# A change to a kernel

A Trainium2 kernel in raw Bass for eight cores. Each change is traced through the code before it is run; then its result is given, and at the end why.

## The inputs

From the reference program:

~~~python
kernel_name = 'mk_adj_resnorm_d1_adj_r2_81babd'
_drawn_inputs = setup_inputs
def setup_inputs(seed: int=0):
    np.random.seed(seed)
    _w = jnp.asarray
    def _rec_inputs():
        import jax
        import jax.numpy as jnp
        _gk = jax.random.key(seed)
        x = -0.000929 + 1 * jax.random.normal(jax.random.fold_in(_gk, 1), (2048, 256), jnp.float32)
        _w = (1.0 + jnp.arange(2048, dtype=jnp.float32)) ** (-0.5)
        _w = _w / _w.mean()
        _pij = jnp.clip(0.0078125 * _w[:, None] * _w[None, :], 0.0, 1.0)
        _a = jax.random.uniform(jax.random.fold_in(_gk, 2), (2048, 2048)) < _pij
        _af = _a.astype(jnp.float32)
        _af = _af * jax.random.uniform(jax.random.fold_in(_gk, 3), (2048, 2048), jnp.float32, 0.05, 5.22011)
        adj = _af
        return (x, adj)
    x, adj = _rec_inputs()
    def _L0_gnn_setup():
        import jax, jax.numpy as jnp
        import numpy as np
        N = 1024
        HID = 256
        H = 8
        key = jax.random.key(seed)
        ks = jax.random.split(key, 8)
        x = jax.random.normal(ks[0], (N, HID), dtype=jnp.float32)
        sp = jax.random.normal(ks[1], (N, N), dtype=jnp.float32)
        zero_mask = jax.random.uniform(ks[2], (N, N)) < 0.2
        spatial_encoding = jnp.where(zero_mask, 0.0, sp)
        edge_encoding = jax.random.normal(ks[3], (N, N), dtype=jnp.float32)
        s = 1.0 / np.sqrt(HID)
        Wq = jax.random.normal(ks[4], (HID, HID * H), dtype=jnp.float32) * s
        Wk = jax.random.normal(ks[5], (HID, HID * H), dtype=jnp.float32) * s
        Wv = jax.random.normal(ks[6], (HID, HID * H), dtype=jnp.float32) * s
        Wout = jax.random.normal(ks[7], (HID * H, HID), dtype=jnp.float32) * (1.0 / np.sqrt(HID * H))
        return {'x': x, 'spatial_encoding': spatial_encoding, 'edge_encoding': edge_encoding, 'Wq': Wq, 'Wk': Wk, 'Wv': Wv, 'Wout': Wout}
    _L0_gnn_all = _L0_gnn_setup()
    _L0_gnn_in = {k: v for k, v in _L0_gnn_all.items() if k in ('Wq', 'Wk', 'Wv', 'Wout')}
    del _L0_gnn_all
    return {'x': x, 'adj': adj, 'L0_gnn_Wq': _L0_gnn_in['Wq'], 'L0_gnn_Wk': _L0_gnn_in['Wk'], 'L0_gnn_Wv': _L0_gnn_in['Wv'], 'L0_gnn_Wout': _L0_gnn_in['Wout']}
def setup_inputs(seed=0):
    import zlib
    import numpy as np
    out = dict(_drawn_inputs(seed))
    spreads = {}
    factors = {}
    for name, (base, spread) in spreads.items():
        noise = np.random.default_rng([zlib.crc32(name.encode()), seed]).standard_normal(out[name].shape)
        drawn = base * np.exp(spread * noise) if base else spread * noise
        out[name] = jnp.asarray(drawn.astype(out[name].dtype))
    for name, factor in factors.items():
        out[name] = (out[name] * factor).astype(out[name].dtype)
    return out
~~~

## The kernel

This version passes the check below. Parts that the changes do not touch are left out, as marked.

~~~python
from contextlib import ExitStack
import concourse.bass as bass
from concourse import mybir
F32 = mybir.dt.float32
F32R = mybir.dt.float32r
ALU = mybir.AluOpType
ACT = mybir.ActivationFunctionType
AX = mybir.AxisListType
CORES = 8
P = 128
BANK = 512
MASKED = -1000000.0
EPS = 1e-5
def build_program(n, d, H):
    nc = bass.Bass("TRN2", target_bir_lowering=False, dynamic_dma_scratch_size=8192)
    R = n // H
    T = d // P
    ST = R // P
    CP = H // 2
    PAIRS = H // 2
    ITEMS = PAIRS * CP
    WIDE = ST * 2 * R
    HALF_SCALE = 0.5 * float(d) ** -0.5
    assert T == 2 and ST == 2 and 2 * R == BANK and 2 * d == BANK and H == CORES and CP == 4
# ... lines 25 to 31 left out
    wout = dram("wout", [H, P, T, d])
    x_first = dram("x_first", [T, P, 2 * R])
    x_t = dram("x_t", [PAIRS - 1, P, T * 2 * R])
    x_n = dram("x_n", [PAIRS, P, 2 * ST * d])
    adj_t = dram("adj_t", [CP, P, ST * 2 * R])
    x_res = dram("x_res", [P, ST, d])
    out = dram("out", [P, ST, d], "ExternalOutput")
    ctx = ExitStack()
    def sb(name, shape, dt=F32):
        return ctx.enter_context(nc.sbuf_tensor(name, shape, dt))
# ... lines 42 to 47 stand in the diff
    qk_hi, qk_lo = sb("qk_hi", [P, 2, 2, 2, R], F32R), sb("qk_lo", [P, 2, 2, 2, R], F32R)
    z_hi, z_lo = sb("z_hi", [P, 2, 2, 2, R], F32R), sb("z_lo", [P, 2, 2, 2, R], F32R)
    logits = [sb(f"logits{u}", [P, WIDE]) for u in range(LOGITS)]
    p_hi = [sb(f"p_hi{h}", [P, ST, BANK], F32R) for h in range(2)]
    p_lo = [sb(f"p_lo{h}", [P, ST, BANK], F32R) for h in range(2)]
    xa_hi, xa_lo = sb("xa_hi", [P, WIDE], F32R), sb("xa_lo", [P, WIDE], F32R)
    xb_hi, xb_lo = sb("xb_hi", [P, WIDE], F32R), sb("xb_lo", [P, WIDE], F32R)
# ... lines 55 to 66 stand in the diff
    eps, std, rstd = sb("eps", [P, 1]), sb("std", [P, ST]), sb("rstd", [P, ST])
    table_warm = sb("table_warm", [P, 2])
    wq_raw, wq_hi, wq_lo = wo_raw, wo_hi, wo_lo
    wk_raw = [raw[:, :].rearrange("p (k t e) -> p k t e", k=2, t=T) for raw in logits[LOGITS - CP:]]
# ... lines 71 to 77 stand in the diff
    wq_in, wk_in = [sem(f"wq_in{e}") for e in range(T)], [sem(f"wk_in{piece}") for piece in range(CP + 2)]
    adj_in, wv_in = [sem(f"adj_in{c}") for c in range(CP)], [sem(f"wv_in{c}") for c in range(CP)]
    first_xt_in = [sem(f"first_xt_in{e}") for e in range(T)]
    xt_in, xn_in, wo_in, res_in = sem("xt_in"), sem("xn_in"), sem("wo_in"), sem("res_in")
    const_steps = sem("const_steps")
    wq_hi_ready, wq_lo_ready = sem("wq_hi_ready"), sem("wq_lo_ready")
    wk_hi_ready, wk_lo_ready = sem("wk_hi_ready"), sem("wk_lo_ready")
    filled, evicted = sem("filled"), sem("evicted")
    mk_hi_ready, q_hi_ready, z_hi_ready = sem("mk_hi_ready"), sem("q_hi_ready"), sem("z_hi_ready")
    second_filled, block_hi_ready, second_lo_ready = sem("second_filled"), sem("block_hi_ready"), sem("second_lo_ready")
    first_xt_hi, first_xt_lo = sem("first_xt_hi"), sem("first_xt_lo")
    wv_hi_ready, wv_lo_ready = sem("wv_hi_ready"), sem("wv_lo_ready")
    xt_hi_ready, xt_lo_ready = sem("xt_hi_ready"), sem("xt_lo_ready")
# ... lines 91 to 108 stand in the diff
    stored = sem("stored")
    Z_LAG, O_LAG = CP, CP + 1
    LAST = PAIRS - 1
    BY_DVE = ITEMS - CP
    BY_POOL_TILES = 2 * BY_DVE
    STEPS = 2 * CP
# ... lines 115 to 164 left out
    def tile_no(i, h):
        return 2 * i + h
    def logits_of(i, h):
        return logits[tile_no(i, h) % LOGITS]
    def sums_after(i):
        p, c = divmod(i, CP)
        return p * (2 * CP - 1) + 2 * c + 1
# ... lines 172 to 177 stand in the diff
        return ps[:, 2 * s + h, 0:d]
    def last_y_no(s, h):
        return 2 * LAST + 2 * s + h
    block = ctx.enter_context(nc.Block())
    @block.sync
    def _(sp):
        def load_first_xt(e):
            half = slice(e * BANK, (e + 1) * BANK)
# ... lines 186 to 199 left out
        def load_wk(piece):
# ... lines 201 to 203 left out
            elif c == 0:
# ... lines 205 to 229 left out
        for p in range(1, PAIRS):
# ... lines 231 to 238 left out
            else:
                load_xn(p)
                for h in range(2 * p - 2, H):
# ... lines 242 to 247 left out
    def _(pe):
# ... lines 249 to 251 left out
        def warm_up():
            pe.wait_ge(const_steps, 2)
            for _ in range(WARM_UPS):
                pe.matmul(ps_m[:, 0:P], ident[:, :], ident[:, :], start=True, stop=True)
            pe.wait_ge(wk_in[0], 16)
            for _ in range(WARM_UPS // 4):
                pe.matmul(ps_m[:, 0:P], ident[:, :], ident[:, :], start=True, stop=True)
# ... lines 259 to 328 left out
        def s_product(i, h, s, a, b, e, **kw):
            p = i // CP
            return pe.matmul(half_of(fill("s", i, h), s), xt_cut(p, a)[:, e, h * R + s * P:h * R + (s + 1) * P],
# ... lines 332 to 354 left out
        def stage_z_high(i, h):
# ... lines 356 to 359 left out
            pe.wait_ge(p_hi_ready, tile_no(i, h) + 1)
# ... lines 361 to 366 left out
        def stage_z_low(i, h):
            pe.wait_ge(p_lo_ready, tile_no(i, h) + 1)
# ... lines 369 to 379 left out
        def stage_o_high(i, k):
# ... lines 381 to 383 left out
            elif c == k == 0:
# ... lines 385 to 408 left out
            for k in range(2):
                for e in range(T):
                    done = o_product(i, k, t, 0, 1, e, start=False, stop=k == 1 and e == T - 1)
            done.then_inc(o_ps, 1)
# ... lines 413 to 456 stand in the diff
        def stage_y(p, h):
            pe.wait_ge(o_lo_ready, p + 1)
            pe.wait_ge(wo_lo_ready, 2 * p + h + 1)
            for s in range(ST):
# ... lines 461 to 467 left out
        def stage_last_y():
            pe.wait_ge(wo_lo_ready, H)
# ... lines 470 to 499 left out
        stage_q(1, 0)
        stage_m(3)
        stage_s(0, 0)
        stage_q(1, 1)
# ... lines 504 to 511 stand in the diff
        transpose_keymax(0, 0)
        stage_s(CP, 0)
        spread_maxes(0, 0)
        stage_s(CP, 1)
        transpose_keymax(0, 1)
        stage_q_high(CP + 1, 0)
        spread_maxes(0, 1)
# ... lines 519 to 524 left out
        stage_s(CP + 1, 1)
        stage_o(0, 1)
        stage_z(1, 0)
        stage_z(1, 1)
# ... lines 529 to 539 stand in the diff
            if c == 0:
                stage_y(p - 2, 0)
            stage_s(g, 1)
# ... lines 543 to 561 stand in the diff
        stage_z_low(i, 1)
        stage_s_high(g, 1)
        spread_maxes(LAST, 0)
        stage_s_low(g, 1)
# ... lines 566 to 569 left out
        spread_maxes(LAST, 1)
        stage_z_low(BY_DVE, 0)
        stage_y(LAST - 1, 0)
        stage_y(LAST - 1, 1)
        stage_z(BY_DVE, 1)
        for i in range(BY_DVE + 1, ITEMS):
            for j in range(2):
# ... lines 577 to 583 stand in the diff
    def _(act):
        def cut_wq(e):
            act.wait_ge(wq_in[e], 16)
            act.activation(wq_hi[:, e, :], wq_raw[:, e, :], ACT.Copy).then_inc(wq_hi_ready, 1)
        def cut_wk(piece):
# ... lines 589 to 593 left out
            act.activation(wk_hi[c % 2][:, blocks, es], wk_raw[c][:, blocks, es], ACT.Copy).then_inc(wk_hi_ready, 1)
        def cut_first_m(k):
# ... lines 596 to 600 left out
            act.activation(m_hi[:, 0, :, cols], first_m(k)[:, :, cols], ACT.Copy,
                           scale=HALF_SCALE).then_inc(block_hi_ready, 1)
        def cut_m(c):
            act.wait_ge(filled, fill("m", c) + 1)
            for half, banks in parts_of(fill("m", c)):
                done = act.activation(m_hi[:, c, half, :], ps[:, banks, :], ACT.Copy, scale=HALF_SCALE)
            done.then_inc(mk_hi_ready, 1)
        def cut_wv(c):
            act.wait_ge(wv_in[c], 16)
            act.activation(wv_hi[:, c, :, :].rearrange("p t e -> p (t e)"), wv_raw[c][:, :],
                           ACT.Copy).then_inc(wv_hi_ready, 1)
        def cut_first_xt(e):
            half = slice(e * BANK, (e + 1) * BANK)
            act.wait_ge(first_xt_in[e], 16)
            act.activation(xa_hi[:, half], staging[:, half], ACT.Copy).then_inc(first_xt_hi, 1)
        def cut_xt(p):
# ... lines 617 to 619 left out
            act.activation(xt_of(p)[0][:, :], staging[:, :], ACT.Copy).then_inc(xt_hi_ready, 1)
        def cut_xn(p):
# ... lines 622 to 626 left out
            act.activation(xa_hi[:, :], staging[:, :], ACT.Copy).then_inc(xn_hi_ready, 1)
        def cut_wo(p, h):
# ... lines 629 to 631 left out
            elif h == 0:
                act.wait_ge(y_ps, 2 * p - 1)
            elif p == LAST:
# ... lines 635 to 639 left out
            act.activation(wo_cut(p, h, 0), wo_raw[:, :, :], ACT.Copy).then_inc(wo_hi_ready, 1)
        def cut_q(i, k):
            f = fill("q", i, k)
            act.wait_ge(filled, f + 1)
            if i >= 2:
                before = {2: 0, 3: 1, 4: 2, 5: 4}.get(i, i - 1)
                act.wait_ge(filled, fill("s", before, 1) + 1)
            for half, banks in parts_of(f):
# ... lines 648 to 667 stand in the diff
            else:
                act.wait_ge(last_shifted, tile_no(i, h) - BY_POOL_TILES + 1)
            if i:
                act.wait_ge(filled, fill("z", i - 1, h) + 1)
            act.activation(p_hi[h][:, :, :].rearrange("p s e -> p (s e)"), logits_of(i, h)[:, :], ACT.Exp,
                           scale=2.0).then_inc(p_hi_ready, 1)
        def exps(i, h):
            act.wait_ge(p_hi_ready, tile_no(i, h) + 1)
            act.activation(logits_of(i, h)[:, :], logits_of(i, h)[:, :], ACT.Exp, scale=2.0).then_inc(exp_ready, 1)
        def cut_z(i, h):
# ... lines 678 to 681 left out
            elif 0 < i <= BY_DVE:
                act.wait_ge(o_ps, 2 * i)
            for half, banks in parts_of(f):
                done = act.activation(z_of(i)[0][:, half, :, h, :],
                                      ps[:, banks, :].rearrange("p t (k r) -> p t k r", k=2), ACT.Copy)
            done.then_inc(z_hi_ready, 1)
        def cut_o(p):
# ... lines 689 to 691 left out
            act.activation(o_cut(p, 0).rearrange("p t h r -> p t (h r)"), ps_o[:, :, :],
                           ACT.Copy).then_inc(o_hi_ready, 1)
        def cut_last_o(t):
            act.wait_ge(o_ps, 2 * (ITEMS - 1) + t + 1)
            act.activation(o_cut(LAST, 0)[:, t, :, :].rearrange("p h r -> p (h r)"), ps_o[:, t, :],
                           ACT.Copy).then_inc(o_hi_ready, 1)
        for e in range(T):
# ... lines 699 to 705 stand in the diff
        cut_wq(1)
        cut_wk(2)
        cut_first_m(0)
        for e in range(T):
# ... lines 710 to 723 left out
        for r in range(2, CP + 1):
            cut_q(r, 0)
            if r < CP:
                cut_wv(2 * (r - 2))
# ... lines 728 to 738 stand in the diff
        cut_q(CP + 1, 1)
        cut_z(0, 0)
        cut_z(0, 1)
        high_p(1, 0)
        exps(1, 0)
        high_p(1, 1)
        exps(1, 1)
        cut_z(1, 0)
# ... lines 747 to 758 stand in the diff
                high_p(i, 1)
                exps(i, 1)
                cut_q(g, 1)
                cut_o(p - 2)
                cut_wo(p - 2, 1)
            else:
# ... lines 765 to 767 left out
                exps(i, 0)
                cut_q(g, 0)
                high_p(i, 1)
                exps(i, 1)
# ... lines 772 to 778 stand in the diff
        high_p(i, 0)
        exps(i, 0)
        cut_q(g, 0)
# ... lines 782 to 788 stand in the diff
        high_p(BY_DVE, 0)
        exps(BY_DVE, 0)
        cut_o(LAST - 1)
# ... lines 792 to 801 left out
            if i == BY_DVE + 1:
                cut_wo(LAST, 0)
            cut_z(i, 0)
# ... lines 805 to 811 stand in the diff
        for s in range(ST):
            act.wait_ge(moments_ready, s + 1)
            act.activation(std[:, s:s + 1], moments[:, s, 1:2], ACT.Sqrt, bias=eps[:, :]).then_inc(std_ready, 1)
    @block.gpsimd
    def _(pool):
        def cut_xt(p):
            pool.wait_ge(xt_hi_ready, p)
            if p > 1:
                pool.wait_ge(max_steps[1], maxes_after(p * CP - 1))
            pool.tensor_tensor(xt_of(p)[1][:, :], staging[:, :], xt_of(p)[0][:, :],
                               ALU.subtract).then_inc(xt_lo_ready, 1)
        def cut_xn(p):
            pool.wait_ge(xn_hi_ready, p + 1)
            pool.tensor_tensor(xa_lo[:, :], staging[:, :], xa_hi[:, :], ALU.subtract).then_inc(xn_lo_ready, 1)
        def cut_wo(p, h):
            pool.wait_ge(wo_hi_ready, 2 * p + h + 1)
            pool.tensor_tensor(wo_cut(p, h, 1), wo_raw[:, :, :], wo_cut(p, h, 0),
                               ALU.subtract).then_inc(wo_lo_ready, 1)
        def cut_wv(c):
            pool.wait_ge(max_steps[c % 2], maxes_after(1 + c // 2))
            pool.wait_ge(masks_joined, 2 * CP - 1)
            pool.wait_ge(bias_ready, c + 1)
            pool.wait_ge(wv_hi_ready, c + 1)
            pool.tensor_tensor(wv_lo[:, c, :, :].rearrange("p t e -> p (t e)"), wv_raw[c][:, :],
                               wv_hi[:, c, :, :].rearrange("p t e -> p (t e)"),
                               ALU.subtract).then_inc(wv_lo_ready, 1)
        def make_mask(c):
            pool.wait_ge(adj_in[c], 16)
            pool.tensor_scalar(masks[c], bias[:, c, :], 0.0, None, ALU.is_equal).then_inc(mask_ready, 1)
# ... lines 841 to 861 stand in the diff
            total, prob = p_sum[h], logits_of(i, h)
            if i >= BY_DVE:
                pool.wait_ge(p_lo_ready, tile_no(i, h) + 1)
# ... lines 865 to 877 stand in the diff
                           pattern=[[-1, P]], channel_multiplier=1).then_inc(const_steps, 1)
        pool.memset(eps[:, :], EPS)
        pool.memset(ones[:, :], 1.0).then_inc(const_steps, 1)
# ... lines 881 to 891 left out
        pool.wait_ge(shifted, 2)
        sum_probs(0, 0)
# ... lines 894 to 896 left out
        sum_probs(0, 1)
        sum_probs(1, 0)
        sum_probs(1, 1)
        for g in range(CP + 2, ITEMS):
# ... lines 901 to 906 left out
            sum_probs(i, 0)
            if c == 0:
                cut_xn(p - 1)
            sum_probs(i, 1)
# ... lines 911 to 915 left out
        sum_probs(BY_DVE, 0)
        cut_wo(LAST - 1, 1)
        sum_probs(BY_DVE, 1)
        for i in range(BY_DVE + 1, ITEMS):
            sum_probs(i, 0)
            if i < ITEMS - 1:
                sum_probs(i, 1)
# ... lines 923 to 926 left out
    def _(dve):
        def cut_wq(e):
            dve.wait_ge(wq_hi_ready, e + 1)
            dve.tensor_tensor(wq_lo[:, e, :], wq_raw[:, e, :], wq_hi[:, e, :], ALU.subtract).then_inc(wq_lo_ready, 1)
        def cut_wk(piece):
            c, blocks, es = wk_pieces[piece]
            dve.wait_ge(wk_hi_ready, piece + 1)
            dve.tensor_tensor(wk_lo[c % 2][:, blocks, es], wk_raw[c][:, blocks, es], wk_hi[c % 2][:, blocks, es],
                              ALU.subtract).then_inc(wk_lo_ready, 1)
        def cut_first_m(k):
            cols = slice(k * d, (k + 1) * d)
            dve.wait_ge(block_hi_ready, k + 1)
            dve.scalar_tensor_tensor(m_lo[:, 0, :, cols], first_m(k)[:, :, cols], HALF_SCALE, m_hi[:, 0, :, cols],
                                     ALU.mult, ALU.subtract).then_inc(second_lo_ready if k else evicted, 1)
        def cut_first_xt(e):
            half = slice(e * BANK, (e + 1) * BANK)
            dve.wait_ge(first_xt_hi, e + 1)
            dve.tensor_tensor(xa_lo[:, half], staging[:, half], xa_hi[:, half], ALU.subtract).then_inc(first_xt_lo, 1)
        def cut_m(c):
            dve.wait_ge(mk_hi_ready, c)
            for half, banks in parts_of(fill("m", c)):
                done = dve.scalar_tensor_tensor(m_lo[:, c, half, :], ps[:, banks, :], HALF_SCALE, m_hi[:, c, half, :],
                                                ALU.mult, ALU.subtract)
            done.then_inc(evicted, 1)
        def make_bias(c):
            dve.wait_ge(mask_ready, c + 1)
# ... lines 953 to 961 stand in the diff
                hi, lo = (cut[:, :, half, k, :].rearrange("p h t r -> p t h r") for cut in qk_of(i))
                done = dve.tensor_tensor(lo, ps[:, banks, :].rearrange("p t (h r) -> p t h r", h=2), hi, ALU.subtract)
            done.then_inc(evicted, 1)
        def add_bias(i, h):
# ... lines 966 to 969 left out
            old = tile_no(i, h) - LOGITS
            if old >= 0:
                dve.wait_ge(summed[h], sums_after(old // 2))
                dve.wait_ge(p_lo_ready, old + 1)
            elif old >= -CP:
                dve.wait_ge(wv_lo_ready, old + CP + 1)
            new, offset = (raw.rearrange("p (s q) -> p s q", s=ST) for raw in (logits_of(i, h)[:, :], bias[:, c, :]))
            for half, banks in parts_of(f):
                done = dve.tensor_tensor(new[:, half, :], ps[:, banks, :], offset[:, half, :], ALU.add)
            done.then_inc(evicted, 1)
        def join_maxes(i, h):
            p, c = divmod(i, CP)
# ... lines 982 to 1012 stand in the diff
        def cut_p(i, h):
            dve.wait_ge(exp_ready, tile_no(i, h) + 1)
            dve.tensor_tensor(p_lo[h][:, :, :].rearrange("p s e -> p (s e)"), logits_of(i, h)[:, :],
                              p_hi[h][:, :, :].rearrange("p s e -> p (s e)"),
                              ALU.subtract).then_inc(p_lo_ready, 1)
        def cut_z(i, h):
            dve.wait_ge(z_hi_ready, 2 * i + h + 1)
            for half, banks in parts_of(fill("z", i, h)):
                hi, lo = (cut[:, half, :, h, :] for cut in z_of(i))
                done = dve.tensor_tensor(lo, ps[:, banks, :].rearrange("p t (k r) -> p t k r", k=2), hi, ALU.subtract)
            done.then_inc(evicted, 1)
        def cut_o(p):
            dve.wait_ge(o_hi_ready, p + 1)
            hi, lo = (o_cut(p, part).rearrange("p t h r -> p t (h r)") for part in range(2))
            dve.tensor_tensor(lo, ps_o[:, :, :], hi, ALU.subtract).then_inc(o_lo_ready, 1)
        def cut_last_o(t):
            dve.wait_ge(o_hi_ready, LAST + t + 1)
            hi, lo = (o_cut(LAST, part)[:, t, :, :].rearrange("p h r -> p (h r)") for part in range(2))
            dve.tensor_tensor(lo, ps_o[:, t, :], hi, ALU.subtract).then_inc(o_lo_ready, 1)
        def sum_probs(i, h):
# ... lines 1033 to 1061 stand in the diff
            if p:
                dve.wait_ge(y_added, 2 * ST * p)
            dve.tensor_tensor(weight[:, :, :], rdenom[:, :, :], keep[:, :].unsqueeze(1).to_broadcast([P, 2, ST]),
                              ALU.mult).then_inc(weight_ready, 1)
        def add_head(p, h):
            for s in range(ST):
# ... lines 1068 to 1072 left out
                dve.wait_ge(weight_ready, p + 1)
                dve.scalar_tensor_tensor(acc[:, s, :], ps_o[:, h, s * d:(s + 1) * d], weight[:, h, s:s + 1],
                                         acc[:, s, :], ALU.mult, ALU.add).then_inc(y_added, 1)
        def add_last(s, h):
            dve.wait_ge(y_ps, last_y_no(s, h) + 1)
            dve.wait_ge(weight_ready, LAST + 1)
            dve.wait_ge(y_added, 2 * ST * LAST + (2 * s + 1 if h else 0))
            dve.scalar_tensor_tensor(acc[:, s, :], y_last(s, h), weight[:, h, s:s + 1],
                                     acc[:, s, :], ALU.mult, ALU.add).then_inc(y_added, 1)
# ... lines 1082 to 1090 left out
        def scale_rows(s):
            dve.wait_ge(rstd_ready, s + 1)
            dve.tensor_scalar(acc[:, s, :], acc[:, s, :], moments[:, s, 0:1], rstd[:, s:s + 1],
                              ALU.subtract, ALU.mult).then_inc(normed, 1)
# ... lines 1095 to 1130 left out
        add_bias(0, 1)
        make_bias(3)
        join_maxes(0, 1)
        for r in range(2, CP + 1):
# ... lines 1135 to 1142 stand in the diff
                reduce_maxes(0, 0)
            join_maxes(r - 1, 1)
        add_bias(CP, 0)
        reduce_maxes(0, 1)
# ... lines 1147 to 1160 left out
        add_bias(CP + 1, 1)
        join_maxes(CP + 1, 1)
        cut_z(1, 0)
        for g in range(CP + 2, ITEMS - 1):
# ... lines 1165 to 1177 stand in the diff
            cut_p(i, 0)
            if c == 0:
                cut_o(p - 2)
            cut_p(i, 1)
# ... lines 1182 to 1187 left out
                join_maxes(g, 1)
            else:
                add_bias(g, 1)
                add_head(p - 2, 0)
# ... lines 1192 to 1221 stand in the diff
        add_head(LAST - 1, 0)
        cut_p(BY_DVE, 1)
        cut_z(BY_DVE, 0)
        add_head(LAST - 1, 1)
# ... lines 1226 to 1229 left out
            if i + 1 < ITEMS:
                shift(i + 1, 0)
            cut_p(i, 1)
            cut_z(i, 0)
# ... lines 1234 to 1244 stand in the diff
    return nc
def kernel(x, adj, L0_gnn_Wq, L0_gnn_Wk, L0_gnn_Wv, L0_gnn_Wout):
    import numpy as np
    from concourse.bass_utils import run_bass_kernel_spmd
    x, adj, wq, wk, wv, wout = (np.asarray(a) for a in (x, adj, L0_gnn_Wq, L0_gnn_Wk, L0_gnn_Wv, L0_gnn_Wout))
    n, d = x.shape
    H = wq.shape[1] // d
    R, T, CP, ST, PAIRS = n // H, d // P, H // 2, n // H // P, H // 2
    lay = np.ascontiguousarray
    wk_t = wk.reshape(d, CP, 2, T, P).transpose(1, 4, 2, 3, 0)
    x_t = x.reshape(PAIRS, 2, R, T, P).transpose(0, 4, 3, 1, 2).reshape(PAIRS, P, T, 2 * R)
    shared = {
# ... lines 1257 to 1260 left out
        "wout": lay(wout.reshape(H, T, P, d).transpose(0, 2, 1, 3)),
        "x_first": lay(x_t[0].transpose(1, 0, 2)),
        "x_t": lay(x_t[1:].reshape(PAIRS - 1, P, T * 2 * R)),
# ... lines 1264 to 1266 left out
    for b in range(CORES):
        rows = adj[b::H]
        in_maps.append(dict(
            shared,
            wq_t=lay(wq[:, b * d:(b + 1) * d].reshape(d, T, P).transpose(1, 2, 0)),
            adj_t=lay(rows.reshape(R, ST, P, CP, 2).transpose(3, 2, 1, 4, 0).reshape(CP, P, ST * 2 * R)),
            x_res=lay(x[b::H].reshape(ST, P, d).transpose(1, 0, 2)),
        ))
    nc = build_program(n, d, H)
    r = run_bass_kernel_spmd(nc, in_maps, core_ids=list(range(CORES)))
    outs = [r.results[b]["out"].transpose(1, 0, 2).reshape(R, d) for b in range(CORES)]
    return lay(np.stack(outs, axis=1).reshape(n, d))
~~~

## The check

Each version is built for the chip and then run in the instruction-level simulator with its race detector on. The run must end, and the outputs must be finite and agree with the reference within bounds. A version can fail by a data race, a semaphore race, a deadlock, NaN or inf, wrong values, a read of memory that it has not written, or a refusal by the build. The simulator fills memory that was never written with NaN and refuses most reads of bytes that still belong to an earlier tile.

## Change 1, to the kernel above

~~~diff
--- before.py
+++ after.py
@@ -42,6 +42,7 @@
     def sem(name):
         return ctx.enter_context(nc.semaphore(name))
     LOGITS = 10
+    SQ, QUADS = 32, P // 32
     m_hi, m_lo = sb("m_hi", [P, CP, T, BANK], F32R), sb("m_lo", [P, CP, T, BANK], F32R)
     wv_hi, wv_lo = sb("wv_hi", [P, CP, T, BANK], F32R), sb("wv_lo", [P, CP, T, BANK], F32R)
     bias = sb("bias", [P, CP, WIDE])
@@ -55,12 +56,14 @@
     staging, wo_raw = sb("staging", [P, WIDE]), sb("wo_raw", [P, T, d])
     wo_hi, wo_lo = sb("wo_hi", [P, T, d], F32R), sb("wo_lo", [P, T, d], F32R)
     acc = sb("acc", [P, ST, d])
-    keymax = [sb(f"keymax{h}", [P, BANK]) for h in range(2)]
-    maxes = [sb(f"maxes{h}", [P, R]) for h in range(2)]
-    rowmax = sb("rowmax", [P, 2, ST])
-    p_sum = [sb(f"p_sum{h}", [P, BANK]) for h in range(2)]
-    den_hi, den_lo, ones_r = sb("den_hi", [P, 2, R], F32R), sb("den_lo", [P, 2, R], F32R), sb("ones_r", [P, P], F32R)
-    den_diag, denom = sb("den_diag", [P, 2 * ST, P]), sb("denom", [P, 2 * ST])
+    keymax_of, p_sum_of = sb("keymax", [P, 2, BANK]), sb("p_sum", [P, 2, BANK])
+    keymax, p_sum = ([both[:, h, :] for h in range(2)] for both in (keymax_of, p_sum_of))
+    maxes, rowmax = sb("maxes", [P, 2, R]), sb("rowmax", [P, 2, ST])
+    denom, all_masked = sb("denom", [P, 2 * ST]), sb("all_masked", [P, BANK])
+    squares, by_quadrant = sb("squares", [P, 2, R]), sb("by_quadrant", [P, QUADS, 2 * R // SQ])
+    query_max, query_sum, query_masked = (sb("query_max", [P, 2 * R // SQ]), sb("query_sum", [P, 2 * R // SQ]),
+                                          sb("query_masked", [P, R // SQ]))
+    rows_masked = sb("rows_masked", [P, ST])
     ident, ones = sb("ident", [P, P]), sb("ones", [P, P])
     keep, rdenom, weight = sb("keep", [P, ST]), sb("rdenom", [P, 2, ST]), sb("weight", [P, 2, ST])
     stats, moments = sb("stats", [P, ST, 6]), sb("moments", [P, ST, 2])
@@ -71,7 +74,6 @@
     wv_raw = logits[LOGITS - CP:]
     wk_hi, wk_lo = ([cut[:, :, :].rearrange("p k (t e) -> p k t e", t=T) for cut in cuts] for cuts in (p_hi, p_lo))
     masks = [wv_lo[:, c, :, :].rearrange("p t e -> p (t e)") for c in range(CP)]
-    all_masked = den_hi[:, :, :].rearrange("p h r -> p (h r)")
     ps = ctx.enter_context(nc.psum_tensor("ps_ring", [P, 5, BANK], F32))
     ps_m = ctx.enter_context(nc.psum_tensor("ps_misc", [P, BANK], F32))
     ps_o = ctx.enter_context(nc.psum_tensor("ps_o", [P, 2, BANK], F32))
@@ -91,18 +93,22 @@
     xn_hi_ready, xn_lo_ready = sem("xn_hi_ready"), sem("xn_lo_ready")
     wo_hi_ready, wo_lo_ready = sem("wo_hi_ready"), sem("wo_lo_ready")
     mask_ready, bias_ready, masks_joined = sem("mask_ready"), sem("bias_ready"), sem("masks_joined")
-    keep_ps, keep_ready = sem("keep_ps"), sem("keep_ready")
+    keep_ready = sem("keep_ready")
     max_steps = [sem(f"max_steps{h}") for h in range(2)]
     keymax_ps, rowmax_ready, maxes_ps, maxes_ready = (
         sem("keymax_ps"), sem("rowmax_ready"), sem("maxes_ps"), sem("maxes_ready"))
+    max_turned, max_squares, max_gathered, max_spread = (
+        sem("max_turned"), sem("max_squares"), sem("max_gathered"), sem("max_spread"))
+    sum_turned, sum_squares, sum_gathered, query_sums = (
+        sem("sum_turned"), sem("sum_squares"), sem("sum_gathered"), sem("query_sums"))
+    masked_folded, masked_turned, masked_squares, masked_gathered, masked_steps = (
+        sem("masked_folded"), sem("masked_turned"), sem("masked_squares"), sem("masked_gathered"), sem("masked_steps"))
     shifted, last_shifted, exp_ready = sem("shifted"), sem("last_shifted"), sem("exp_ready")
     summed = [sem(f"summed{h}") for h in range(2)]
     p_hi_ready, p_lo_ready = sem("p_hi_ready"), sem("p_lo_ready")
     o_ps, o_hi_ready, o_lo_ready = sem("o_ps"), sem("o_hi_ready"), sem("o_lo_ready")
-    sums_joined, den_hi_ready, den_lo_ready = sem("sums_joined"), sem("den_hi_ready"), sem("den_lo_ready")
-    diag_ready, denom_ready = sem("diag_ready"), sem("denom_ready")
-    ones_ready, denom_ps, rdenom_ready, weight_ready = (
-        sem("ones_ready"), sem("denom_ps"), sem("rdenom_ready"), sem("weight_ready"))
+    sums_joined, denom_ready, rdenom_ready, weight_ready = (
+        sem("sums_joined"), sem("denom_ready"), sem("rdenom_ready"), sem("weight_ready"))
     y_ps, y_added = sem("y_ps"), sem("y_added")
     stats_ready, moments_ready, std_ready, rstd_ready, normed = (
         sem("stats_ready"), sem("moments_ready"), sem("std_ready"), sem("rstd_ready"), sem("normed"))
@@ -172,6 +178,12 @@
     def maxes_after(i):
         p, c = divmod(i, CP)
         return p * STEPS + 2 * c + (2 if c == CP - 1 else 1)
+    def by_pe(p):
+        return p in (0, LAST)
+    def maxes_made(p, h):
+        return p + 2 if p else h + 1
+    def reduced(p, h):
+        return h + 1 if p == 0 else 2 + h + 1
     def first_m(k):
         return ps_o[:, :, :] if k else ps[:, bank_of(0, 0):bank_of(0, 1) + 1, :]
     def y_last(s, h):
@@ -413,44 +425,23 @@
         def transpose_keymax(p, h):
             pe.wait_ge(max_steps[h], (p + 1) * STEPS)
             if h:
-                pe.wait_ge(rowmax_ready, 2 * p + 1)
+                pe.wait_ge(rowmax_ready, reduced(p, 0))
                 if p == 0:
                     pe.wait_ge(maxes_ready, 1)
-                elif p == LAST:
+                else:
                     pe.wait_ge(last_shifted, 1)
             elif p:
-                pe.wait_ge(maxes_ready, 2 * p)
-                if p > 1:
-                    pe.wait_ge(diag_ready, p if p == LAST else p - 1)
-            else:
-                pe.wait_ge(keep_ready, 1)
+                pe.wait_ge(maxes_ready, 2)
             for s in range(ST):
                 done = pe.transpose(ps_m[:, h * R + s * P:h * R + (s + 1) * P], keymax[h][:, s * P:(s + 1) * P],
                                     ident[:, :])
             done.then_inc(keymax_ps, 1)
         def spread_maxes(p, h):
-            pe.wait_ge(rowmax_ready, 2 * p + h + 1)
+            pe.wait_ge(rowmax_ready, reduced(p, h))
             for s in range(ST):
                 done = pe.transpose(ps_m[:, h * R + s * P:h * R + (s + 1) * P],
                                     rowmax[:, h, s:s + 1].to_broadcast([P, P]), ident[:, :])
             done.then_inc(maxes_ps, 1)
-        def count_masked():
-            pe.wait_ge(masks_joined, 2 * CP - 1)
-            pe.wait_ge(ones_ready, 1)
-            for s in range(ST):
-                for k in range(2):
-                    done = pe.matmul(ps_m[:, 2 * s:2 * s + 2], all_masked[:, k * R + s * P:k * R + (s + 1) * P],
-                                     ones_r[:, 0:2], start=k == 0, stop=k == 1)
-            done.then_inc(keep_ps, 1)
-        def sum_probs(p):
-            pe.wait_ge(den_lo_ready, p + 1)
-            pe.wait_ge(maxes_ready, min(2 * p + 4, H - 2))
-            if p == LAST:
-                pe.wait_ge(last_shifted, 2 * CP)
-            for den in (den_hi, den_lo):
-                done = pe.matmul(ps_m[:, :], ones_r[:, :], den[:, :, :].rearrange("p h r -> p (h r)"),
-                                 start=den is den_hi, stop=den is den_lo)
-            done.then_inc(denom_ps, 1)
         def y_product(p, h, y, s, e, a, b, **kw):
             return pe.matmul(y, o_cut(p, a)[:, e, h, s * P:(s + 1) * P], wo_cut(p, h, b)[:, e, :],
                              skip_group_check=True, **kw)
@@ -504,8 +495,6 @@
         stage_s(0, 1)
         for r in range(2, CP + 1):
             stage_q(r, 0)
-            if r == CP:
-                count_masked()
             stage_s(r - 1, 0)
             stage_q(r, 1)
             stage_s(r - 1, 1)
@@ -529,11 +518,7 @@
         for g in range(CP + 2, ITEMS - 1):
             p, c = divmod(g, CP)
             stage_q(g, 0)
-            if c == 0:
-                spread_maxes(p - 1, 1)
             stage_o(g - O_LAG, 0)
-            if c == 0:
-                sum_probs(p - 2)
             stage_q(g, 1)
             stage_o(g - O_LAG, 1)
             stage_s(g, 0)
@@ -543,19 +528,13 @@
             if c == 0:
                 stage_y(p - 2, 1)
             stage_z(g - Z_LAG, 0)
-            if c == CP - 1:
-                transpose_keymax(p, 0)
             stage_z(g - Z_LAG, 1)
-            if c == CP - 1:
-                transpose_keymax(p, 1)
-                spread_maxes(p, 0)
         g, i = ITEMS - 1, BY_DVE - 1
         stage_q(g, 0)
         stage_o(i - 1, 0)
         stage_q(g, 1)
         stage_o(i - 1, 1)
         stage_s(g, 0)
-        sum_probs(LAST - 1)
         stage_z(i, 0)
         stage_z_high(i, 1)
         transpose_keymax(LAST, 0)
@@ -577,7 +556,6 @@
                 stage_z(i, j)
                 stage_o(i - 1, j)
         stage_last_o(0)
-        sum_probs(LAST)
         stage_last_o(1)
         stage_last_y()
     @block.scalar
@@ -648,20 +626,9 @@
                 done = act.activation(qk_of(i)[0][:, :, half, k, :].rearrange("p h t r -> p t h r"),
                                       ps[:, banks, :].rearrange("p t (h r) -> p t h r", h=2), ACT.Copy)
             done.then_inc(q_hi_ready, 1)
-        def copy_maxes(p, h):
-            act.wait_ge(maxes_ps, 2 * p + h + 1)
-            if p:
-                act.wait_ge(shifted, tile_no(p * CP - 1, h) + 1)
-            act.activation(maxes[h][:, :], ps_m[:, h * R:(h + 1) * R], ACT.Copy).then_inc(maxes_ready, 1)
-        def cut_sums(p):
-            act.wait_ge(sums_joined, 2 * (p + 1))
-            if p:
-                act.wait_ge(denom_ps, p)
-            else:
-                act.wait_ge(keep_ps, 1)
-            for h in range(2):
-                done = act.activation(den_hi[:, h, :], p_sum[h][:, 0:R], ACT.Copy)
-            done.then_inc(den_hi_ready, 1)
+        def copy_maxes(h):
+            act.wait_ge(maxes_ps, h + 1)
+            act.activation(maxes[:, h, :], ps_m[:, h * R:(h + 1) * R], ACT.Copy).then_inc(maxes_ready, 1)
         def high_p(i, h):
             if tile_no(i, h) < BY_POOL_TILES:
                 act.wait_ge(shifted, tile_no(i, h) + 1)
@@ -699,7 +666,6 @@
             act.dma_start(wq_raw[:, e, :], wq_t[e]).then_inc(wq_in[e], 16)
         act.wait_ge(const_steps, 3)
         act.activation(table_warm[:, :], ones[:, 0:2], ACT.Exp)
-        act.activation(ones_r[:, :], ones[:, :], ACT.Copy).then_inc(ones_ready, 1)
         cut_wk(0)
         cut_wq(0)
         cut_wk(1)
@@ -728,11 +694,11 @@
             cut_q(r, 1)
             if r < CP:
                 cut_wv(2 * (r - 2) + 1)
-        copy_maxes(0, 0)
+        copy_maxes(0)
         cut_xn(0)
         high_p(0, 0)
         exps(0, 0)
-        copy_maxes(0, 1)
+        copy_maxes(1)
         cut_q(CP + 1, 0)
         high_p(0, 1)
         exps(0, 1)
@@ -747,12 +713,9 @@
         for g in range(CP + 2, ITEMS - 1):
             p, c = divmod(g, CP)
             i = g - Z_LAG
-            if c == 0:
-                copy_maxes(p - 1, 0)
             cut_z(i - 1, 1)
             if c == 0:
                 cut_q(g, 0)
-                copy_maxes(p - 1, 1)
                 high_p(i, 0)
                 exps(i, 0)
                 cut_xn(p - 1)
@@ -772,7 +735,6 @@
                 cut_q(g, 1)
             if c == CP - 1:
                 cut_xt(p + 1)
-                cut_sums(p - 1)
             cut_z(i, 0)
         g, i = ITEMS - 1, BY_DVE - 1
         cut_z(i - 1, 1)
@@ -782,7 +744,6 @@
         high_p(i, 1)
         exps(i, 1)
         cut_q(g, 1)
-        cut_sums(LAST - 1)
         cut_z(i, 0)
         cut_xn(LAST)
         cut_z(i, 1)
@@ -805,7 +766,6 @@
         act.wait_ge(const_steps, 3)
         act.activation(table_warm[:, :], ones[:, 0:2], ACT.Sqrt)
         cut_z(ITEMS - 1, 1)
-        cut_sums(LAST)
         cut_wo(LAST, 1)
         for t in range(T):
             cut_last_o(t)
@@ -841,21 +801,21 @@
         def join_masks(c):
             pool.wait_ge(mask_ready, c + 1)
             if c == 0:
-                pool.tensor_tensor(all_masked, masks[c][:, 0:BANK], masks[c][:, BANK:WIDE],
+                pool.tensor_tensor(all_masked[:, :], masks[c][:, 0:BANK], masks[c][:, BANK:WIDE],
                                    ALU.mult).then_inc(masks_joined, 1)
             else:
                 for s in range(ST):
                     pool.wait_ge(masks_joined, 2 * c - 1 + s)
-                    pool.tensor_tensor(all_masked, all_masked, masks[c][:, s * BANK:(s + 1) * BANK],
+                    pool.tensor_tensor(all_masked[:, :], all_masked[:, :], masks[c][:, s * BANK:(s + 1) * BANK],
                                        ALU.mult).then_inc(masks_joined, 1)
         def shift(i, h):
-            pool.wait_ge(maxes_ready, 2 * (i // CP) + h + 1)
+            pool.wait_ge(maxes_ready, maxes_made(i // CP, h))
             if i == 1:
                 pool.wait_ge(shifted, 2)
             if h == 0 and i > 1 and i % CP:
                 pool.wait_ge(max_steps[1], maxes_after(i + Z_LAG - 1))
             tile = logits_of(i, h)[:, :].rearrange("p (k q) -> p k q", q=R)
-            pool.tensor_tensor(tile, tile, maxes[h][:, :].unsqueeze(1).to_broadcast([P, WIDE // R, R]),
+            pool.tensor_tensor(tile, tile, maxes[:, h, :].unsqueeze(1).to_broadcast([P, WIDE // R, R]),
                                ALU.subtract).then_inc(shifted, 1)
         def sum_probs(i, h):
             p, c = divmod(i, CP)
@@ -865,13 +825,13 @@
             pool.wait_ge(exp_ready, tile_no(i, h) + 1)
             if c == 0:
                 if p:
-                    pool.wait_ge(den_lo_ready, p)
-                pool.tensor_tensor(total[:, :], prob[:, 0:BANK], prob[:, BANK:WIDE], ALU.add).then_inc(summed[h], 1)
+                    pool.wait_ge(sum_turned, p)
+                pool.tensor_tensor(total, prob[:, 0:BANK], prob[:, BANK:WIDE], ALU.add).then_inc(summed[h], 1)
             else:
                 pool.wait_ge(summed[h], sums_after(i - 1))
-                pool.tensor_tensor(total[:, :], total[:, :], prob[:, 0:BANK], ALU.add).then_inc(summed[h], 1)
+                pool.tensor_tensor(total, total, prob[:, 0:BANK], ALU.add).then_inc(summed[h], 1)
                 pool.wait_ge(summed[h], sums_after(i) - 1)
-                pool.tensor_tensor(total[:, :], total[:, :], prob[:, BANK:WIDE], ALU.add).then_inc(summed[h], 1)
+                pool.tensor_tensor(total, total, prob[:, BANK:WIDE], ALU.add).then_inc(summed[h], 1)
         pool.memset(ident[:, :], 0.0).then_inc(const_steps, 1)
         pool.wait_ge(const_steps, 1)
         pool.affine_select(out=ident[:, :], in_=ident[:, :], compare_op=ALU.not_equal, fill=1.0, base=0,
@@ -953,9 +913,30 @@
             dve.scalar_tensor_tensor(bias[:, c, :], masks[c], 0.5 * MASKED, bias[:, c, :],
                                      ALU.mult, ALU.add).then_inc(bias_ready, 1)
         def make_keep():
-            dve.wait_ge(keep_ps, 1)
-            dve.tensor_scalar(keep[:, :], ps_m[:, 0:2 * ST].rearrange("p (s o) -> p s o", o=2)[:, :, 0],
-                              2 * P - 0.5, None, ALU.is_lt).then_inc(keep_ready, 1)
+            dve.wait_ge(masks_joined, 2 * CP - 1)
+            dve.tensor_tensor(all_masked[:, 0:R], all_masked[:, 0:R], all_masked[:, R:BANK],
+                              ALU.mult).then_inc(masked_folded, 1)
+            dve.wait_ge(masked_folded, 1)
+            dve.wait_ge(max_squares, 1)
+            dve.transpose(squares[:, 0, :], all_masked[:, 0:R]).then_inc(masked_turned, 1)
+            dve.wait_ge(masked_turned, 1)
+            dve.wait_ge(max_spread, 1)
+            dve.tensor_reduce(by_quadrant[:, 0, 0:R // SQ], squares[:, 0, :].rearrange("p (b k) -> p b k", k=SQ), AX.X,
+                              ALU.min).then_inc(masked_squares, 1)
+            dve.wait_ge(masked_squares, 1)
+            for a in range(1, QUADS):
+                dve.tensor_copy(by_quadrant[0:SQ, a, 0:R // SQ],
+                                by_quadrant[a * SQ:(a + 1) * SQ, 0, 0:R // SQ]).then_inc(masked_gathered, 1)
+            dve.wait_ge(masked_gathered, QUADS - 1)
+            dve.tensor_reduce(query_masked[0:SQ, :], by_quadrant[0:SQ, :, 0:R // SQ].rearrange("p a b -> p b a"), AX.X,
+                              ALU.min).then_inc(masked_steps, 1)
+            dve.wait_ge(masked_steps, 1)
+            for a in range(QUADS):
+                dve.tensor_copy(rows_masked[a * SQ:(a + 1) * SQ, :],
+                                query_masked[0:SQ, :].rearrange("p (s a) -> p a s", a=QUADS)[:, a, :]
+                                ).then_inc(masked_steps, 1)
+            dve.wait_ge(masked_steps, QUADS + 1)
+            dve.tensor_scalar(keep[:, :], rows_masked[:, :], 0.5, None, ALU.is_lt).then_inc(keep_ready, 1)
         def cut_q(i, k):
             dve.wait_ge(q_hi_ready, 2 * i + k + 1)
             for half, banks in parts_of(fill("q", i, k)):
@@ -982,31 +963,57 @@
             new, key = logits_of(i, h), keymax[h]
             dve.wait_ge(evicted, fill("s", i, h) + 1)
             if c == 0:
-                if p:
-                    dve.wait_ge(keymax_ps, 2 * (p - 1) + h + 1)
-                dve.tensor_tensor(key[:, :], new[:, 0:BANK], new[:, BANK:WIDE], ALU.max).then_inc(max_steps[h], 1)
+                if p and by_pe(p - 1):
+                    dve.wait_ge(keymax_ps, h + 1)
+                elif p:
+                    dve.wait_ge(max_turned, p - 1)
+                dve.tensor_tensor(key, new[:, 0:BANK], new[:, BANK:WIDE], ALU.max).then_inc(max_steps[h], 1)
             else:
                 for s in range(ST):
                     dve.wait_ge(max_steps[h], p * STEPS + 2 * c - 1 + s)
-                    dve.tensor_tensor(key[:, :], key[:, :], new[:, s * BANK:(s + 1) * BANK],
+                    dve.tensor_tensor(key, key, new[:, s * BANK:(s + 1) * BANK],
                                       ALU.max).then_inc(max_steps[h], 1)
             if c == CP - 1:
                 dve.wait_ge(max_steps[h], (p + 1) * STEPS - 1)
                 dve.tensor_tensor(key[:, 0:R], key[:, 0:R], key[:, R:BANK], ALU.max).then_inc(max_steps[h], 1)
         def reduce_maxes(p, h):
-            dve.wait_ge(keymax_ps, 2 * p + h + 1)
+            dve.wait_ge(keymax_ps, reduced(p, h))
             if h and p < LAST:
-                dve.wait_ge(maxes_ready, 2 * p + 1)
+                dve.wait_ge(maxes_ready, 1)
             dve.tensor_reduce(rowmax[:, h, :], ps_m[:, h * R:(h + 1) * R].rearrange("p (s k) -> p s k", s=ST), AX.X,
                               ALU.max).then_inc(rowmax_ready, 1)
+        def spread_maxes(p):
+            for h in range(2):
+                dve.wait_ge(max_steps[h], (p + 1) * STEPS)
+            if p > 1:
+                dve.wait_ge(sum_squares, p - 1)
+            dve.transpose(squares[:, :, :], keymax_of[:, :, 0:R]).then_inc(max_turned, 1)
+            dve.wait_ge(max_turned, p)
+            if p > 1:
+                dve.wait_ge(query_sums, (QUADS + 1) * (p - 1))
+            dve.tensor_reduce(by_quadrant[:, 0, :], squares[:, :, :].rearrange("p h (b k) -> p (h b) k", k=SQ), AX.X,
+                              ALU.max).then_inc(max_squares, 1)
+            dve.wait_ge(max_squares, p)
+            for a in range(1, QUADS):
+                dve.tensor_copy(by_quadrant[0:SQ, a, :], by_quadrant[a * SQ:(a + 1) * SQ, 0, :]).then_inc(max_gathered, 1)
+            dve.wait_ge(max_gathered, (QUADS - 1) * p)
+            dve.tensor_reduce(query_max[0:SQ, :], by_quadrant[0:SQ, :, :].rearrange("p a n -> p n a"), AX.X,
+                              ALU.max).then_inc(max_spread, 1)
+            dve.wait_ge(max_spread, QUADS * (p - 1) + 1)
+            for a in range(1, QUADS):
+                dve.tensor_copy(query_max[a * SQ:(a + 1) * SQ, :], query_max[0:SQ, :]).then_inc(max_spread, 1)
+            dve.wait_ge(max_spread, QUADS * p)
+            dve.wait_ge(shifted, 2 * CP * p)
+            dve.transpose(maxes[:, :, :].rearrange("p h (b k) -> p (h b) k", k=SQ),
+                          query_max[:, :].unsqueeze(2).to_broadcast([P, 2 * R // SQ, SQ])).then_inc(maxes_ready, 1)
         def shift_second():
             dve.wait_ge(maxes_ready, 2)
             dve.wait_ge(shifted, 1)
             tile = logits_of(0, 1)[:, :].rearrange("p (k q) -> p k q", q=R)
-            dve.tensor_tensor(tile, tile, maxes[1][:, :].unsqueeze(1).to_broadcast([P, WIDE // R, R]),
+            dve.tensor_tensor(tile, tile, maxes[:, 1, :].unsqueeze(1).to_broadcast([P, WIDE // R, R]),
                               ALU.subtract).then_inc(shifted, 1)
         def shift(i, h):
-            dve.wait_ge(maxes_ps, 2 * LAST + (1 if tile_no(i, h) == BY_POOL_TILES else 2))
+            dve.wait_ge(maxes_ps, 2 + (1 if tile_no(i, h) == BY_POOL_TILES else 2))
             tile = logits_of(i, h)[:, :].rearrange("p (k q) -> p k q", q=R)
             dve.tensor_tensor(tile, tile, ps_m[:, h * R:(h + 1) * R].unsqueeze(1).to_broadcast([P, WIDE // R, R]),
                               ALU.subtract).then_inc(last_shifted, 1)
@@ -1033,29 +1040,42 @@
             total, prob = p_sum[h], logits_of(i, h)
             dve.wait_ge(exp_ready, tile_no(i, h) + 1)
             dve.wait_ge(summed[h], sums_after(i - 1))
-            dve.tensor_tensor(total[:, :], total[:, :], prob[:, 0:BANK], ALU.add).then_inc(summed[h], 1)
+            dve.tensor_tensor(total, total, prob[:, 0:BANK], ALU.add).then_inc(summed[h], 1)
             dve.wait_ge(summed[h], sums_after(i) - 1)
-            dve.tensor_tensor(total[:, :], total[:, :], prob[:, BANK:WIDE], ALU.add).then_inc(summed[h], 1)
+            dve.tensor_tensor(total, total, prob[:, BANK:WIDE], ALU.add).then_inc(summed[h], 1)
         def join_sums(p):
             for h in range(2):
                 total = p_sum[h]
                 dve.wait_ge(summed[h], sums_after(CP * p + CP - 1))
                 dve.tensor_tensor(total[:, 0:R], total[:, 0:R], total[:, R:BANK], ALU.add).then_inc(sums_joined, 1)
-        def cut_sums(p):
-            dve.wait_ge(den_hi_ready, p + 1)
-            for h in range(2):
-                done = dve.tensor_tensor(den_lo[:, h, :], p_sum[h][:, 0:R], den_hi[:, h, :], ALU.subtract)
-            done.then_inc(den_lo_ready, 1)
-        def pick_sums(p):
-            dve.wait_ge(denom_ps, p + 1)
+        def invert_sums(p):
+            dve.wait_ge(sums_joined, 2 * (p + 1))
+            dve.wait_ge(max_squares, min(p + 1, LAST - 1))
+            if p < LAST - 1:
+                dve.wait_ge(max_spread, QUADS * (p + 1))
+            if p == 0:
+                dve.wait_ge(keep_ready, 1)
+            else:
+                dve.wait_ge(sum_squares, p)
+            dve.transpose(squares[:, :, :], p_sum_of[:, :, 0:R]).then_inc(sum_turned, 1)
+            dve.wait_ge(sum_turned, p + 1)
+            if p:
+                dve.wait_ge(query_sums, (QUADS + 1) * p)
+            dve.tensor_reduce(by_quadrant[:, 0, :], squares[:, :, :].rearrange("p h (b k) -> p (h b) k", k=SQ), AX.X,
+                              ALU.add).then_inc(sum_squares, 1)
+            dve.wait_ge(sum_squares, p + 1)
+            for a in range(1, QUADS):
+                dve.tensor_copy(by_quadrant[0:SQ, a, :], by_quadrant[a * SQ:(a + 1) * SQ, 0, :]).then_inc(sum_gathered, 1)
+            dve.wait_ge(sum_gathered, (QUADS - 1) * (p + 1))
+            dve.tensor_reduce(query_sum[0:SQ, :], by_quadrant[0:SQ, :, :].rearrange("p a n -> p n a"), AX.X,
+                              ALU.add).then_inc(query_sums, 1)
+            dve.wait_ge(query_sums, (QUADS + 1) * p + 1)
             if p:
                 dve.wait_ge(rdenom_ready, p)
-            dve.tensor_tensor(den_diag[:, :, :], ps_m[:, :].rearrange("p (s q) -> p s q", q=P),
-                              ident[:, :].unsqueeze(1).to_broadcast([P, 2 * ST, P]), ALU.mult).then_inc(diag_ready, 1)
-        def invert_sums(p):
-            dve.wait_ge(diag_ready, p + 1)
-            dve.tensor_reduce(denom[:, :], den_diag[:, :, :], AX.X, ALU.add).then_inc(denom_ready, 1)
-            dve.wait_ge(denom_ready, p + 1)
+            for a in range(QUADS):
+                dve.tensor_copy(denom[a * SQ:(a + 1) * SQ, :],
+                                query_sum[0:SQ, :].rearrange("p (n a) -> p a n", a=QUADS)[:, a, :]).then_inc(query_sums, 1)
+            dve.wait_ge(query_sums, (QUADS + 1) * (p + 1))
             dve.reciprocal(rdenom[:, :, :].rearrange("p h s -> p (h s)"), denom[:, :]).then_inc(rdenom_ready, 1)
         def make_weights(p):
             dve.wait_ge(rdenom_ready, p + 1)
@@ -1135,8 +1155,6 @@
             cut_q(r, 0)
             add_bias(r - 1, 0)
             join_maxes(r - 1, 0)
-            if r == CP:
-                make_keep()
             cut_q(r, 1)
             add_bias(r - 1, 1)
             if r == CP:
@@ -1165,13 +1183,12 @@
             p, c = divmod(g, CP)
             i = g - Z_LAG
             if c == 0:
-                reduce_maxes(p - 1, 1)
+                spread_maxes(p - 1)
+                if p == 2:
+                    make_keep()
             cut_z(i - 1, 1)
-            if c == 0:
-                cut_sums(p - 2)
             cut_q(g, 0)
             if c == 0:
-                pick_sums(p - 2)
                 invert_sums(p - 2)
                 make_weights(p - 2)
             cut_q(g, 1)
@@ -1192,30 +1209,26 @@
                 join_maxes(g, 0)
                 add_head(p - 2, 1)
                 join_maxes(g, 1)
-            if c == CP - 1:
-                reduce_maxes(p, 0)
             cut_z(i, 0)
         g, i = ITEMS - 1, BY_DVE - 1
         cut_z(i - 1, 1)
         cut_q(g, 0)
         join_sums(LAST - 1)
         cut_q(g, 1)
-        cut_sums(LAST - 1)
         cut_p(i, 0)
         cut_p(i, 1)
         add_bias(g, 0)
-        pick_sums(LAST - 1)
         join_maxes(g, 0)
         cut_z(i, 0)
         reduce_maxes(LAST, 0)
+        invert_sums(LAST - 1)
+        make_weights(LAST - 1)
         cut_z(i, 1)
         shift(BY_DVE, 0)
         add_bias(g, 1)
         join_maxes(g, 1)
         cut_p(BY_DVE, 0)
         reduce_maxes(LAST, 1)
-        invert_sums(LAST - 1)
-        make_weights(LAST - 1)
         cut_o(LAST - 1)
         shift(BY_DVE, 1)
         shift(BY_DVE + 1, 0)
@@ -1234,11 +1247,9 @@
         sum_probs(ITEMS - 1, 1)
         join_sums(LAST)
         cut_z(ITEMS - 1, 1)
-        cut_sums(LAST)
-        cut_last_o(0)
-        pick_sums(LAST)
         invert_sums(LAST)
         make_weights(LAST)
+        cut_last_o(0)
         cut_last_o(1)
         normalise()
     ctx.close()
~~~

### Trace

1. Hunks in order.
   - Buffers: `SQ=32`, `QUADS=4`. `keymax`/`p_sum` become halves of `[P,2,512]` tensors and `maxes` becomes `[P,2,256]`. `den_hi`, `den_lo`, `ones_r`, `den_diag` go. `squares`, `by_quadrant`, `query_*`, `rows_masked` come, and `all_masked` becomes its own tensor.
   - Semaphores: 6 removed, 13 added. Helpers `by_pe`, `maxes_made`, `reduced` added.
   - PE: `count_masked` and `sum_probs` removed; key-max transposes stay for pairs 0 and 3 only.
   - ACT: `cut_sums` removed, `copy_maxes` only for pair 0.
   - Pool: `all_masked` indexing, `shift` waits `maxes_made`, `sum_probs` waits `sum_turned`.
   - DVE: new `make_keep`, `spread_maxes`, `invert_sums`; `join_maxes`/`reduce_maxes` waits renumbered; call order moved.

2. Space. Removed per partition: 3×2048+512 = 6656 bytes. Added: 2048+2048+256+64+64+32+8 = 4520. The footprint shrinks. Seven more semaphores net.

3. Does the block arithmetic give the right query? Here R=256, CP=4, LAST=3. After the 32×32 transpose, `squares[32a+k', h, 32b+k]` holds key 32a+k, query 32b+k'. Reducing k gives `by_quadrant[32a+k',0,8h+b]`. Copies bring quadrants 1..3 to partitions 0..31, and the reduce over a finishes the query. The last transpose of `query_max` broadcast over 32 columns gives `maxes[p,h,32b+k]` = the maximum of query 32b+k on every partition. The layout is right, since all four quadrants of `query_max` were filled.

4. Sums: `"p (n a) -> p a n"` takes column 4n+a with n=2h+s, so b=4s+a and query = 128s+32a+k', landing on partition 32a+k'. That matches `rdenom` `(h s)`. Mask: `(s a)` column 4s+a, the same query. `adj_t` gives `(st, k, q)`, so folding `0:R` with `R:BANK` joins the two key parities; the minimum of 0/1 values replaces the count, and `< 0.5` keeps the sense.

5. Are the operands legal? Each transpose has 128 partitions and 512 elements (256 in `make_keep`), multiples of 32; SBUF to SBUF is the path the Trainium skill gives for the VectorE transpose. The quadrant copies have one input, and start at 0/32/64/96; the skill's hang rule needs two SBUF tensor inputs in different quadrants. The skill does not say whether three-dimensional operands are accepted, and nothing printed contradicts them.

6. Counts in `spread_maxes`, called at g=8 (p=1) and g=12 (p=2). `max_steps` reaches 1+6+1=8 per pair, so the waits are 16 and 24. `max_turned` 1, 2; `max_squares` 1, 2; `max_gathered` 3, 6; `max_spread` 1→4, then 5→8. For p=2, `sum_squares` ≥1 and `query_sums` ≥5 come from `invert_sums(0)` at g=8. All agree.

7. Is `maxes` overwritten while shifts read it? `dve.wait_ge(shifted, 2 * CP * p)` wants 8, then 16: every shift of the earlier pair. Readers wait `maxes_made` = 3, 4, met by two ACT copies plus one or two DVE transposes. Closed.

8. Can that wait hang? DVE stops at g=8 for Pool's `shift(3,1)`. Its wait is on `max_steps[1]` for item 6, joined by DVE at g=6. The Pool loop head is left out, but shift(3) and sums at that trip need only work of g≤7. The removed ACT `copy_maxes(p-1, h)` demanded the same shifts. No cycle follows.

9. `query_max` is rewritten at p=2; the earlier transpose still reading? There is no direct wait. The transpose raises `maxes_ready` to 3; Pool `shift(4,·)` waits for it and raises `shifted`; ACT's `high_p` and `exps` follow; DVE `cut_p(4,·)` waits `exp_ready`. That chain finishes before g=12, so the hazard closes transitively.

10. `make_keep` at g=8: `masks_joined` 7 = 1+2×3. `squares` is freed by `max_squares` 1, `by_quadrant` by `max_spread` 1, whose first increment is the final reduce. `masked_gathered` 3, `masked_steps` 1 then 5. Every read after a write has its wait, as the skill's stale-read warning requires.

11. `invert_sums`: p=0 waits `max_squares` 1, `max_spread` 4, `keep_ready`; p=1 waits 2, 8, `sum_squares` 1; p=2 and 3 wait `max_squares` 2 and `sum_squares` 2, 3. `query_sums` goes 1→5, 6→10, 11→15, 16→20. `denom` waits `rdenom_ready`. Pool's restart of `p_sum` waits `sum_turned` p, after the transpose. The left-out `join_sums` of the loop keeps its place; the removed ACT `cut_sums` needed it at c=3.

12. `keymax`: pair 1 waits `keymax_ps` h+1, pairs 2 and 3 wait `max_turned` 1 and 2. The last pair goes over PE: `keymax_ps` and `rowmax_ready` 3, 4, `maxes_ps` 3, 4. All match `reduced` and `shift`.

13. Bank `ps_m`: the first PE transpose lost `keep_ready`, but the masked count that used the bank is gone too. The LAST transpose waits `maxes_ready` 2, after both ACT copies. Head 1 waits `last_shifted` 1, so DVE has left the bank. DVE's head 1 reduce waits `keymax_ps` 4. No two engines meet there.

14. Tail: did `sum_probs(LAST)` also protect the ring for `stage_last_y`? Its inputs need `cut_last_o`, hence finished `stage_last_o`, whose products take the low Z cut that `cut_z(ITEMS - 1, 1)` writes after reading the ring. The left-out waits of `stage_last_o` are unchanged. `make_weights(2)` moved up needs `y_added` 8, reached in the g loop; `make_weights(3)` needs 12, reached by the two `add_head(LAST - 1, ·)`. No cycle.

15. Weighing: no fault followed. The riskiest access is the rewrite of `maxes` while Pool shifts; `dve.wait_ge(shifted, 2 * CP * p)` closes it. The remaining doubt is the builder's view of the multi-dimensional transposes. The version is expected to pass.

Verdict before the run: it passes the check (chance of passing: 80 in 100).

### Result

The version passed the check.

## Why change 1 passed

A near version deadlocked:

~~~text
DeadlockException: Deadlock detected!
simulate(): machine quiescent with 5 timeline(s) still parked — deadlock:
  Core 0: DVE waits for PE, PE waits for DVE.
  Core 0: DVE is stuck at I-3855 (EventSemaphore, just before kernel.py:1018): maxes_ps (Sem153) is 3 and must be >= 7. PE I-2106 (Matmult, kernel.py:442) would add 1, but comes 19 instructions after I-2087, where PE is stuck. What has yet to be added would bring it only to 4.
[cut]
~~~

From that version to this one:

~~~diff
--- before.py
+++ after.py
@@ -1014,5 +1014,5 @@
                               ALU.subtract).then_inc(shifted, 1)
         def shift(i, h):
-            dve.wait_ge(maxes_ps, 2 * LAST + (1 if tile_no(i, h) == BY_POOL_TILES else 2))
+            dve.wait_ge(maxes_ps, 2 + (1 if tile_no(i, h) == BY_POOL_TILES else 2))
             tile = logits_of(i, h)[:, :].rearrange("p (k q) -> p k q", q=R)
             dve.tensor_tensor(tile, tile, ps_m[:, h * R:(h + 1) * R].unsqueeze(1).to_broadcast([P, WIDE // R, R]),
~~~

The easiest break is the count on `maxes_ps`. Before, PE spread the maxima of all four pairs, two increments each, so the last pair's were numbers 7 and 8. The change drops `spread_maxes(p, 0)` and `spread_maxes(p - 1, 1)` from the PE loop, leaving pairs 0 and `LAST`: four increments in all, the last pair's being 3 and 4. DVE's `shift` now asks for `2 + (1 if tile_no(i, h) == BY_POOL_TILES else 2)`, exactly 3 and then 4.

The near version kept `2 * LAST + ...`, so its first last-pair shift asked for 7. Its run names it: `maxes_ps` is 3, must be >= 7, and "What has yet to be added would bring it only to 4". The wait could never be met. PE's own stop is likely the first wait of `transpose_keymax(LAST, 1)`, on `max_steps[1]`, since `join_maxes(g, 1)` stands behind that shift on DVE; its later wait on `last_shifted` needs the shift too. The message does not name the wait.

The rule comes from the code and the message: a wait may not ask for more than all the increments of its semaphore add up to. The new code keeps to it elsewhere too: `keymax_ps` and `rowmax_ready` go through `reduced`, ending at 3 and 4. `maxes` is rewritten only after `dve.wait_ge(shifted, 2 * CP * p)`, 8 and then 16. How a chip behaves was not run.

The trace in hindsight. The forecast was right. Step 12 decided it: `maxes_ps` 3, 4 against `shift`, the very count the near version had wrong.

Step 8 is false where it says of `shift(3,1)` "Its wait is on `max_steps[1]` for item 6": that wait stands under `if h == 0`, so it belongs to `shift(3,0)`, ahead on the same queue; `shift(3,1)` itself waits for `maxes_ready` 2.

Step 8 also rested on the left-out head of the Pool loop, step 11 on the left-out `join_sums` and step 14 on the left-out `stage_last_o`. The pass settles, for this build and simulator, step 5's doubt about multi-dimensional transposes, and that the g=8 stop does not hang.

To carry over. When a change takes some iterations' increments off a semaphore, recount every later wait that computes its threshold from the iteration number, above all in a consumer on another engine.
